# A change to a kernel

A Trainium2 kernel in raw Bass. Each change is traced through the code before it is run; then its result is given, and at the end why.

## The inputs

From the reference program:

~~~python
kernel_name = 'mk_decoder_preln_d1_seqx_r8_65db7a'
~~~

The reference program's inputs, by name, type and shape:

~~~text
x: float32 [16, 64, 512]
ctx_4096: float32 [16, 64, 512]
L0_attn_w_q: float32 [512, 4096]
L0_attn_w_k: float32 [512, 1024]
L0_attn_w_v: float32 [512, 1024]
L0_attn_w_o: float32 [4096, 512]
L0_attn_w_lq: float32 [512, 128]
L0_attn_w_lk: float32 [128, 4096]
L0_attn_w_lv: float32 [512, 4096]
L0_attn_w_lo: float32 [4096, 512]
L0_xattn_Wq: float32 [512, 64]
L0_xattn_Wk: float32 [512, 64]
L0_xattn_Wv: float32 [512, 64]
L0_xattn_Wo: float32 [64, 512]
L0_xattn_bo: float32 [64]
L0_xattn_g: float32 [1, 64, 1]
L0_ffn_w_gate: float32 [1376, 512]
L0_ffn_w_up: float32 [1376, 512]
L0_ffn_w_down: float32 [512, 1376]
L0_ffn_ri_in: int32 [512]
L0_ffn_ri_mid: int32 [1376]
~~~

## The kernel

This version passes the check below. Parts that the changes do not touch are left out, as marked.

~~~python
from contextlib import ExitStack
import numpy as np
import concourse.bass as bass
from concourse import mybir
P = 128
BATCH, SEQ, DM = 16, 64, 512
TOK = BATCH * SEQ
NT = TOK // P
KT = DM // P
HEADS, KVH, HD = 32, 8, 128
GROUP = HEADS // KVH
HB = 2 * GROUP
# ... lines 13 to 18 left out
FF = 1376
FT = -(-FF // P)
QB16 = 16
TINY = 1e-8
ROUND = 1.5 * 2.0 ** 23
ALU = mybir.AluOpType
ACT = mybir.ActivationFunctionType
AX = mybir.AxisListType
# ... lines 27 to 33 stand in the diff
    c[:, C_ID:C_ID + P] = np.eye(P, dtype=np.float32)
    inv = (np.float32(1.0) / np.float32(10000.0) ** (np.arange(0, HD, 2, dtype=np.float32) / np.float32(HD)))
    freq = np.outer(np.arange(SEQ, dtype=np.float32), inv.astype(np.float32)).astype(np.float32)
    cos, sin = np.cos(freq).T, np.sin(freq).T
    c[0:64, C_COS:C_COS + SEQ] = cos / WS
    c[64:128, C_COS:C_COS + SEQ] = cos / WS
    c[0:64, C_SIN:C_SIN + SEQ] = -sin / WS
    c[64:128, C_SIN:C_SIN + SEQ] = sin / WS
    q = np.arange(P) % SEQ
    c[:, C_MASK:C_MASK + SEQ] = np.where(np.arange(SEQ)[None, :] <= q[:, None], 0.0, -1e30)
# ... lines 44 to 50 stand in the diff
class Chain:
    def __init__(self, engine, sem):
        self.engine, self.sem, self.base, self.n = engine, sem, 0, 0
    def link(self, instruction):
        self.mark(instruction)
        self.wait()
    def mark(self, instruction):
        self.n += 1
        instruction.then_inc(self.sem, 1)
    def wait(self):
        self.engine.wait_ge(self.sem, self.base + self.n)
    def enter(self, start, it, per_body):
        self.base, self.n = it * per_body + start, 0
def layernorm_tile(nc, X, st, t):
    return nc.vector.bn_stats(st[:, t, :], X[:, t, :])
def layernorm_finish(chain, nc, st, mv, rs):
    chain.wait()
    for t in range(NT):
        chain.mark(nc.vector.bn_aggr(mv[:, t, :], st[:, t, :]))
    chain.wait()
    return nc.vector.tensor_scalar(rs[:, :], mv[:, :, 1], EPS, None, ALU.add)
def layernorm_stats(dve, chain, nc, X, st, mv, rs, loaded=None):
    for t in range(NT):
        if loaded:
            dve.wait_ge(loaded[t], 16)
        chain.mark(layernorm_tile(nc, X, st, t))
    return layernorm_finish(chain, nc, st, mv, rs)
# ... lines 78 to 105 left out
def attention_phase(nc, X, const, const_in, x_loaded, x_in, w_q, w_k, w_v, w_o, w_lq, w_lk, w_lv, w_lo,
                    idx_in, idx_mid, ri_in_cols, ri_mid_cols, ri_mid_last, wT_blocks, wdT_blocks, scratch, scratch_d,
                    u_stored, sem):
    with ExitStack() as ctx:
        def sb(name, shape, dt=F32):
            return ctx.enter_context(nc.sbuf_tensor(name, shape, dt))
        def ps(name, shape, dt=F32):
            return ctx.enter_context(nc.psum_tensor(name, shape, dt))
        ident = const[:, C_ID:C_ID + P]
# ... lines 115 to 121 left out
        st = u_scale[:, :, :].rearrange("p u b -> p (u b)")[:, 0:6 * NT].rearrange("p (t s) -> p t s", s=6)
        mv = u_rec[:, :, :].rearrange("p u b -> p (u b)")[:, 0:2 * NT].rearrange("p (t s) -> p t s", s=2)
        rs = u_rec[:, :, :].rearrange("p u b -> p (u b)")[:, 2 * NT:3 * NT]
        NW = 2 * KT + 1
        w_raw = sb("w_raw", [P, 2, NW, P])
        w16 = sb("w16", [P, 2, 2, NW, P], F16)
# ... lines 128 to 147 left out
        xn = s_sb[:, :, :].rearrange("p a b -> p (a b)").rearrange("p (a b) -> p a b", a=2)
# ... lines 149 to 169 left out
        PJ = [ps(f"PJ{i}", [P, HALF]) for i in range(2)]
        S = ps("S", [P, 2 * NT, SEQ])
        S_flat = S[:, :, :].rearrange("p a b -> p (a b)")
        TBS = ps("TB", [P, 2, 4, P])
        TB = [TBS[:, i] for i in range(2)]
# ... lines 175 to 181 left out
        const_loaded, wlq_loaded = sem("const_loaded"), sem("wlq_loaded")
        w_loaded = [sem("w_loaded0"), sem("w_loaded1")]
        kv_loaded, o_loaded = sem("kv_loaded"), sem("o_loaded")
        dve_own = sem("dve_own")
        var_ready, root_ready, xn_ready = sem("var_ready"), sem("root_ready"), sem("xn_ready")
        xt_psum, xt_hi, xt_lo = sem("xt_psum"), sem("xt_hi"), sem("xt_lo")
        wlq_hi, wlq_lo, lq_psum, lq_hi, lq_lo = (sem(n) for n in ("wlq_hi", "wlq_lo", "lq_psum", "lq_hi", "lq_lo"))
        wt_hi, wt_lo, kv_hi, kv_lo, o_hi, o_lo = (sem(n) for n in ("wt_hi", "wt_lo", "kv_hi", "kv_lo", "o_hi", "o_lo"))
        pj_full, pj_free = sem("pj_full"), sem("pj_free")
        q_roped, lk_roped, k_roped = sem("q_roped"), sem("lk_roped"), sem("k_roped")
        s_full, shifted, exp_done, p_ready = sem("s_full"), sem("shifted"), sem("exp_done"), sem("p_ready")
        t_full, t_free = sem("t_full"), sem("t_free")
        b_full, a_hi, a_lo = sem("b_full"), sem("a_hi"), sem("a_lo")
        out_full, x_added = sem("out_full"), sem("x_added")
        p_low, value_low = sem("p_low"), sem("value_low")
        idx_loaded, u_in, u_full, u_copied = sem("idx_loaded"), sem("u_in"), sem("u_full"), sem("u_copied")
        u_max, u_scaled, rec_ready, u_ratio = sem("u_max"), sem("u_scaled"), sem("u_rec_ready"), sem("u_ratio")
        u_round, u_whole, u_quant, u_hi, u_lo = (sem(n) for n in ("u_round", "u_whole", "u_quant", "u_hi", "u_lo"))
# ... lines 200 to 213 left out
        block = ctx.enter_context(nc.Block())
        @block.sync
        def _(sp):
            def load_head(par, n):
                sp.dma_start(w_raw[:, par, 0:KT, :], wq_v[:, :, bass.ts(n, P)]).then_inc(w_loaded[par], 16)
                sp.dma_start(w_raw[:, par, KT, :], w_lk[:, bass.ts(n, P)]).then_inc(w_loaded[par], 16)
                sp.dma_start(w_raw[:, par, KT + 1:NW, :], wlv_v[:, :, bass.ts(n, P)]).then_inc(w_loaded[par], 16)
            def load_kv(g):
                sp.dma_start(kv_raw[:, 0:KT, :], wk_v[:, :, bass.ts(g, P)]).then_inc(kv_loaded, 16)
                sp.dma_start(kv_raw[:, KT:, :], wv_v[:, :, bass.ts(g, P)]).then_inc(kv_loaded, 16)
            def load_o(g):
                for part, src in enumerate((wo_v, wlo_v)):
                    sp.dma_start(o_raw[:, part], src[:, bass.ts(g, GROUP), :]).then_inc(o_loaded, 16)
            for t in range(NT):
                sp.dma_start(X[:, t, :], x_in[t * P:(t + 1) * P, :]).then_inc(x_loaded[t], 16)
            sp.dma_start(wlq_raw[:, :, :], w_lq.rearrange("(k p) n -> p k n", p=P)).then_inc(wlq_loaded, 16)
            load_kv(0)
            load_head(0, 0)
            load_head(1, 1)
            load_o(0)
            def body(it, first, last):
                for h in range(HB):
                    if not (last and h >= HB - 2):
                        sp.wait_ge(wt_hi, it * HB + h + 1)
                        sp.wait_ge(wt_lo, it * HB + h + 1)
                        load_head(h % 2, it * HB + h + 2)
                    g = h // 4
                    if h % 4 == 0 and not (last and g == 1):
                        sp.wait_ge(kv_hi, it * 2 + g + 1)
                        sp.wait_ge(kv_lo, it * 2 + g + 1)
                        load_kv(it * 2 + g + 1)
                    if h % 4 == 1 and not (first and g == 0):
                        sp.wait_ge(o_lo, 2 * (it * 2 + g))
                        load_o(it * 2 + g)
            body(0, True, False)
            with sp.Fori(1, ITERS - 1) as it:
                body(it, False, False)
            body(ITERS - 1, False, True)
        @block.gpsimd
        def _(pool):
            pool.dma_start(idx_in[:, :], ri_in_cols).then_inc(idx_loaded, 16)
            pool.dma_start(idx_mid[:, 0:FT - 1], ri_mid_cols).then_inc(idx_loaded, 16)
            pool.dma_start(idx_mid[0:rows_of(FT - 1), FT - 1:FT], ri_mid_last).then_inc(idx_loaded, 16)
            pool.wait_ge(idx_loaded, 48)
            def gather(p):
                d = PAIRS[p]
                if p >= 1:
                    pool.wait_ge(u_lo, p)
                for u in range(2):
                    for k, i in enumerate(d.tiles):
                        if d.down:
                            n = rows_of(i)
                            out, idx, table = unit_in[0:n, u, k, :], idx_mid[0:n, i:i + 1], wdT_blocks[d.o + u]
                        else:
                            out, idx, table = unit_in[:, u, k, 0:d.n], idx_in[:, i:i + 1], wT_blocks[u][d.i]
                        pool.indirect_dma_start(out=out, out_offset=None, in_=table[:, :],
                                                in_offset=bass.IndirectOffsetOnAxis(ap=idx, axis=0)).then_inc(u_in, 16)
            def store(p):
                d = PAIRS[p]
                pool.wait_ge(u_lo, p + 1)
                for u in range(2):
                    if d.down:
                        r = slice((d.o + u) * P, (d.o + u + 1) * P)
                        pool.dma_start(scratch_d[r, :, DM * d.c:DM * d.c + d.w], unit16[:, u, :, 0:d.w]).then_inc(u_stored, 16)
# ... lines 278 to 298 left out
        def _(act):
# ... lines 300 to 339 left out
            def take(base, k, dst, scale, extra=None):
                act.wait_ge(pj_full, base + k + 1)
                src = PJ[k % 2][:, :]
                if len(dst.shape) == 3:
                    src = src.rearrange("p (t d) -> p t d", d=HD)
# ... lines 345 to 418 left out
        def _(dve):
# ... lines 420 to 490 left out
            def unit_scales(p):
                d = PAIRS[p]
                dve.wait_ge(u_full, p + 1)
                for u in d.parts:
                    ins = nc.vector.tensor_reduce(d.per_block(u_rec, u), d.columns(TBW, u), AX.X, ALU.max,
                                                  apply_absolute_value=True)
# ... lines 497 to 584 left out
        def _(pe):
# ... lines 586 to 744 left out
def cross_phase(nc, X, const, const_in, gather_rows, ctx_loaded, ctx_in, ctxT_in, WqT, WkT, Wv, WoT, bo, gain, sem):
    with ExitStack() as stack:
        def sb(name, shape, dt=F32):
            return stack.enter_context(nc.sbuf_tensor(name, shape, dt))
        def ps(name, shape, dt=F32):
            return stack.enter_context(nc.psum_tensor(name, shape, dt))
        CH = SEQ
        XH, XD = 8, 64
        HID = XH * XD
        JT = HID // P
        NN = DM // P
        ident = const[:, C_ID:C_ID + P]
# ... lines 757 to 759 left out
        st = sb("x_st", [P, NT, 6])
        mv = sb("x_mv", [P, NT, 2])
        rs = sb("x_rs", [P, NT])
        xn = sb("x_xn", [P, DM])
# ... lines 764 to 767 left out
        w16 = sb("x_w16", [P, 2, 2, HID], F16)
# ... lines 769 to 793 left out
        TB = [ps(f"x_TB{i}", [P, 4, P]) for i in range(2)]
        GB = ps("x_GB", [P, DM])
# ... lines 796 to 802 left out
        block = stack.enter_context(nc.Block())
        @block.sync
        def _(sp):
            sp.dma_start(w_raw[0:64, 0, :], WqT).then_inc(s["wqk_loaded"], 16)
            sp.dma_start(w_raw[64:128, 0, :], WqT).then_inc(s["wqk_loaded"], 16)
            sp.dma_start(w_raw[0:64, 1, :], WkT).then_inc(s["wqk_loaded"], 16)
            sp.dma_start(w_raw[64:128, 1, :], WkT).then_inc(s["wqk_loaded"], 16)
            for t in range(NT):
                sp.dma_start(ctx_raw[:, t, :], ctx_in[t * P:(t + 1) * P, :]).then_inc(ctx_loaded[t], 16)
                if t == 0:
                    sp.dma_start(wv_sb[:, :, :], Wv.rearrange("(h e) c -> e h c", e=XD)).then_inc(s["wvo_loaded"], 16)
                    sp.dma_start(wo_sb[:, :, :], WoT.rearrange("(h e) c -> e h c", e=XD)).then_inc(s["wvo_loaded"], 16)
            for r in range(2):
                sp.dma_start(bo_sb[64 * r:64 * r + 64, :], bo.rearrange("(c o) -> c o", o=1)).then_inc(s["small_loaded"], 16)
                sp.dma_start(g_raw[64 * r:64 * r + 64, :], gain.rearrange("a c o -> (a c) o")).then_inc(s["small_loaded"], 16)
            sp.dma_start(const_x[:, :], const_in[:, C_ONES:C_END]).then_inc(s["const2"], 16)
            def load_ct(par, b):
                src = ctxT_in[bass.ds(b, 1), :, :].rearrange("o (k p) c -> p (o k) c", p=P)
                sp.dma_start(ct[:, par], src).then_inc(ct_loaded[par], 16)
            load_ct(0, 0)
            load_ct(1, 1)
            with sp.Fori(0, NT - 1) as it:
                for par in range(2):
                    sp.wait_ge(s["g_full"], it * 2 + par + 1)
                    load_ct(par, it * 2 + par + 2)
        @block.scalar
        def _(act):
            def copy(dst, src, scale=1.0):
                return nc.scalar.activation(dst, src, ACT.Copy, scale=scale)
# ... lines 832 to 917 left out
        def _(pool):
            def norm(n, par, half):
                pool.wait_ge(s["qrec_ready"], n * 2 + half + 1)
                c = slice(2 * half, 2 * half + 2)
                v3 = qs[:, par, c, :].rearrange("p a (h d) -> p (a h) d", d=XD)
                r3 = qsum[:, par, c, :].rearrange("p a h -> p (a h)").unsqueeze(2).to_broadcast([P, 2 * XH, XD])
                nc.gpsimd.tensor_tensor(v3, v3, r3, ALU.mult).then_inc(s["q_normed"], 1)
            def context_low(n):
                t, r = divmod(n, 2)
                a, b = slice(64 * r, 64 * r + 64), slice(64 - 64 * r, 128 - 64 * r)
                pool.wait_ge(s["cs_hi"], n + 1)
                nc.gpsimd.tensor_tensor(CS[b, n, :], ctx_raw[a, t, :], CS[a, n, :], ALU.subtract).then_inc(s["cs_lo"], 1)
                pool.wait_ge(s["cs_lo"], n + 1)
            for n in range(2):
                context_low(n)
            norm(0, 0, 0)
            norm(0, 0, 1)
            pool.wait_ge(s["q_normed"], 2)
            context_low(2)
            context_low(3)
            for i in range(4):
                norm(1 + i // 2, 1 - i // 2, i % 2)
                pool.wait_ge(s["q_normed"], 3 + i)
                for n in range(3 * i + 4, 3 * i + 7):
                    context_low(n)
            for n in range(3, BATCH):
                norm(n, n % 2, 0)
                norm(n, n % 2, 1)
                gather_rows(pool, range(2 * (n - 3), min(2 * (n - 2), 2 * FT)))
        @block.vector
        def _(dve):
# ... lines 949 to 960 left out
            def x_low(t):
                dve.wait_ge(s["xn_ready"], t + 1)
                for r in range(2):
                    a, b = slice(64 * r, 64 * r + 64), slice(64 - 64 * r, 128 - 64 * r)
                    dve.wait_ge(s["xs_hi"], 2 * t + r + 1)
                    nc.vector.tensor_tensor(row(XS[b, bass.ds(2 * t + r, 1), :]), xn[a, :],
                                            row(XS[a, bass.ds(2 * t + r, 1), :]), ALU.subtract).then_inc(s["xs_lo"], 1)
            def k_max(n, par, j):
                dve.wait_ge(s["k_full"], n * JT + j + 1)
                own.link(nc.vector.tensor_reduce(kmax[:, par, j:j + 1], KB[j % 2][:, :], AX.X, ALU.max))
                nc.vector.tensor_scalar(knmax[:, par, j:j + 1], kmax[:, par, j:j + 1], -1 / WS, None,
                                        ALU.mult).then_inc(s["kneg_ready"], 1)
            def q_shift(n, par, i):
# ... lines 974 to 976 left out
                nc.vector.tensor_tensor(qs[:, par, i, :].rearrange("p (h d) -> p h d", d=XD), v3,
                                        qmax[:, i, :].unsqueeze(2).to_broadcast([P, XH, XD]),
                                        ALU.subtract).then_inc(s["q_free"], 1)
# ... lines 980 to 986 left out
            for t in range(NT):
                if t == 3:
                    dve.wait_ge(s["wqk_hi"], 1)
                    nc.vector.scalar_tensor_tensor(w16[:, :, 1, :], w_raw[:, :, :], WS, w16[:, :, 0, :],
                                                   ALU.mult, ALU.subtract).then_inc(s["wqk_lo"], 1)
                own.mark(layernorm_tile(nc, X, st, t))
            layernorm_finish(own, nc, st, mv, rs).then_inc(s["var_ready"], 1)
            k_max(0, 0, 0)
            k_max(0, 0, 1)
            dve.wait_ge(s["root_ready"], 1)
# ... lines 997 to 1069 left out
            own.wait()
        @block.tensor
        def _(pe):
# ... lines 1073 to 1187 left out
                broadcast(t)
SPLIT = 128
FP8_MAX = 448.0
GSCALE = 448.0 * 6.0
# ... lines 1192 to 1211 stand in the diff
            if m < 2:
                return BB[b % NB][:, :, :, 0:n], w16[:, m, :, :, i * P:i * P + n]
            return (BB[b % NB][0:n].rearrange("p a k c -> p a (k c)"), wd16[0:n, :, i, :])
# ... lines 1215 to 1233 stand in the diff
                            ins = nc.tensor.transpose(BB[b % NB][:, a, k, 0:n], halves[m][0:n, i, a, k * P:(k + 1) * P],
                                                      ident16[0:n, 0:n])
                        else:
# ... lines 1237 to 1269 stand in the diff
    own.link(nc.vector.tensor_tensor(y, y, m, ALU.add))
# ... lines 1271 to 1277 stand in the diff
        def ps(name, shape, dt=F32):
            return stack.enter_context(nc.psum_tensor(name, shape, dt))
        ident = const[:, C_ID:C_ID + P]
        NB = DM // QB16
        NBH = FF // QB16
        ON = (DM - SPLIT) // QB16
        OH = (FF - SPLIT) // QB16
# ... lines 1285 to 1298 stand in the diff
        rec = sb("f_rec", [P, NB])
        xq = sb("f_xq", [P, DM])
        mm = sb("f_mm", [P, 2, FF])
        m_shift = sb("f_m_shift", [P, 1])
        m2 = sb("f_m2", [P, SPLIT])
        A16 = sb("f_A16", [P, 2, KT, TOK], F16)
# ... lines 1305 to 1312 stand in the diff
        hfloor = sb("f_hfloor", [P, 1])
        gm = sb("f_gm", [P, 3])
        hs = sb("f_hs", [P, 3, NT, NBH])
        h_split = sb("f_h_split", [P, NT, SPLIT])
        o_amax = sb("f_o_amax", [P, 3, SPLIT // QB16])
        res = sb("f_res", [P, SPLIT])
        hq = sb("f_hq", [P, FF])
        hT = sb("f_hT", [P, 2, FT, P], F16)
        M_FLOOR = R4 * 2.0 ** -6
        TB = [ps(f"f_TB{i}", [P, 4, P]) for i in range(3)]
# ... lines 1323 to 1337 stand in the diff
                    .then_inc(s["y_stored"], 16)
            sp.wait_ge(s["y_stored"], 16 * NT)
# ... lines 1340 to 1347 stand in the diff
                own.link(nc.gpsimd.tensor_tensor(xq[:, :], xq[:, :], mm[:, 0, 0:DM], ALU.add))
                own.link(nc.gpsimd.tensor_tensor(xq[:, :], xq[:, :], mm[:, 0, 0:DM], ALU.subtract))
                nc.gpsimd.tensor_tensor(blocks(xq[:, :]), blocks(xq[:, :]), spread(scale[:, :], P, NB), ALU.mult)\
                    .then_inc(s["xq_rounded"], 1)
            pool.wait_ge(s["hmax_ready"], 1)
            nc.gpsimd.partition_all_reduce(hall[:, :], h1[:, :], P, RMAX).then_inc(s["hall_ready"], 1)
        @block.scalar
# ... lines 1355 to 1366 stand in the diff
            def body(t, last):
                for c in range(NC):
                    if c == NC - 1 and not last:
                        high(t + 1)
# ... lines 1371 to 1383 left out
            for t in range(NT):
                if t + 1 < NT:
                    magnitude(t + 1)
                for c in range(3):
                    act.wait_ge(s["ht_full"], t * 3 + c + 1)
                    for n, w, lo in transposed_parts(c):
                        ins = copy(hT[0:n, 0, lo:lo + w, :], TB[c][0:n, lo - 4 * c:lo - 4 * c + w, :])
                    ins.then_inc(s["ht_hi"], 1)
        @block.vector
# ... lines 1393 to 1416 stand in the diff
                own.link(nc.vector.tensor_scalar(dst_s, amax_, 1 / FP8_MAX, floor_, ALU.mult, ALU.max))
                own.link(nc.vector.reciprocal(dst_r, dst_s))
            def second(rest, floor_):
                nb = SPLIT // QB16
                own.link(nc.vector.tensor_reduce(o_amax[:, 0, :], blocks(rest), AX.X, ALU.max,
                                                 apply_absolute_value=True))
                scales(o_amax[:, 1, :], o_amax[:, 2, :], o_amax[:, 0, :], floor_)
                own.link(nc.vector.tensor_tensor(blocks(rest), blocks(rest), spread(o_amax[:, 2, :], P, nb), ALU.mult))
                round_fp8(nc, own, rest, m2[:, :])
                own.link(nc.vector.tensor_tensor(blocks(rest), blocks(rest), spread(o_amax[:, 1, :], P, nb), ALU.mult))
            def a_lo(t):
                dve.wait_ge(s["a_hi"], t + 1)
# ... lines 1429 to 1438 stand in the diff
            def token_rounding():
                own.link(nc.vector.tensor_scalar(mm[:, 0, 0:DM].bitcast(I32), xq[:, :].bitcast(I32), EXPONENT, None,
                                                 ALU.bitwise_and))
                nc.vector.tensor_scalar(mm[:, 0, 0:DM], mm[:, 0, 0:DM], 2.0 ** -6, R4, ALU.max, ALU.mult)\
# ... lines 1443 to 1449 stand in the diff
                    .then_inc(s["aq_ready"], 1)
            token_ratios(0)
            token_rounding()
# ... lines 1453 to 1456 left out
            def hidden(t, c):
# ... lines 1458 to 1461 left out
                nc.vector.scalar_tensor_tensor(ht, gate[:, c % 2, :], 0.5 / WS / WS, UA[c % 2][:, 0:CW],
                                               ALU.mult, ALU.mult).then_inc(s["gu_free"], 1)
            def largest(t, c):
                dve.wait_ge(s["gu_free"], t * NC + c + 3)
                hb = H[:, bass.ds(t, 1), (c - 1) * CW:(c + 1) * CW].rearrange("p o (b e) -> p (o b) e", e=QB16)
                nc.vector.tensor_reduce(row(hmax[:, bass.ds(t, 1), (c - 1) * CW // QB16:(c + 1) * CW // QB16]),
                                        hb, AX.X, ALU.max, apply_absolute_value=True).then_inc(s["max_ready"], 1)
# ... lines 1469 to 1490 left out
            nc.vector.tensor_reduce(h1[:, :], hmax[:, :, :], AX.XY, ALU.max).then_inc(s["hmax_ready"], 1)
# ... lines 1492 to 1498 left out
            nc.vector.tensor_scalar(hs[:, 2], hs[:, 0], gm[:, 1:2], None, ALU.mult).then_inc(s["scales_ready"], 1)
# ... lines 1500 to 1516 left out
            def quantise(t):
# ... lines 1518 to 1530 left out
                nc.vector.scalar_tensor_tensor(hq[:, FF - SPLIT:], res[:, :], gm[:, 1:2], hq[:, FF - SPLIT:],
                                               ALU.mult, ALU.add).then_inc(s["hq_ready"], 1)
# ... lines 1533 to 1540 left out
                quantise(t)
            x_add(NT - 2)
            h_lo(NT - 1)
            x_add(NT - 1)
# ... lines 1545 to 1576 stand in the diff
                    pe.wait_ge(s["gu_free"], t * NC + c + 1)
                    for m, bank in enumerate((GA[c % 2], UA[c % 2])):
                        for k in range(KT):
                            for q, (a, b) in enumerate(PASSES):
# ... lines 1581 to 1597 left out
            def down_product(t, first):
# ... lines 1599 to 1601 left out
                for i in range(FT):
                    n = rows_of(i)
                    for q, (a, b) in enumerate(PASSES):
                        ins = nc.tensor.matmul(YB[:, :], hT[0:n, a, i, :], wd16[0:n, b, i, :],
                                               start=(i == 0 and q == 0), stop=(i == FT - 1 and q == 2))
                ins.then_inc(s["y_full"], 1)
            for t in range(NT):
# ... lines 1609 to 1616 stand in the diff
            return ctx.enter_context(nc.semaphore(name))
        tile_loaded = [sem(f"tile_loaded{t}") for t in range(NT)]
        X = ctx.enter_context(nc.sbuf_tensor("X", [P, NT, DM], F32))
        const = ctx.enter_context(nc.sbuf_tensor("const", [P, C_COMMON], F32))
        idx_in = ctx.enter_context(nc.sbuf_tensor("p_idx_in", [P, KT], I32))
        idx_mid = ctx.enter_context(nc.sbuf_tensor("p_idx_mid", [P, FT], I32))
        u_stored = sem("u_stored")
        attention_phase(nc, X, const, const_in, tile_loaded, x_in, w_q, w_k, w_v, w_o, w_lq, w_lk, w_lv, w_lo,
                        idx_in, idx_mid, ri_in_cols, ri_mid_cols, ri_mid_last, wT_blocks, wdT_blocks, scratch, scratch_d,
                        u_stored, sem)
        gathered = ctx.enter_context(nc.sbuf_tensor("p_gathered", [P, 2, FT * DM], F32))
        halves = [gathered[:, m, :].bitcast(F16).rearrange("p (i a k) -> p i a k", i=FT, a=2) for m in range(2)]
        g_mid = [sem("p_g_mid0"), sem("p_g_mid1")]
        def gather_rows(pool, which):
            pool.wait_ge(u_stored, 32 * len(PAIRS))
            for m, i in (divmod(j, FT) for j in which):
                n = rows_of(i)
                pool.indirect_dma_start(
                    out=halves[m][0:n, i].rearrange("p a k -> p (a k)"), out_offset=None, in_=scratch[m][:, :],
# ... lines 1636 to 1648 stand in the diff
    nc = bacc.Bacc("TRN2", target_bir_lowering=False, num_devices=1)
    arrays, args = {}, []
    def give(name, a):
        a = np.ascontiguousarray(a)
        arrays[name] = a
        args.append(nc.dram_tensor(name, a.shape, mybir.dt.from_np(a.dtype), kind="ExternalInput").ap())
# ... lines 1655 to 1667 left out
    for n, flip in (("Wq", True), ("Wk", True), ("Wv", False), ("Wo", True), ("bo", False), ("g", False)):
        a = np.asarray(inputs["L0_xattn_" + n])
        give("x_" + n, a.T if flip else a)
    args.append([give_blocks(n, np.asarray(inputs["L0_ffn_" + n]).T, P) for n in ("w_gate", "w_up")])
# ... lines 1672 to 1678 stand in the diff
    args.append(nc.dram_tensor("out", (TOK, DM), F32, kind="ExternalOutput").ap())
    decoder_layer(nc, *args)
    r = run_bass_kernel_spmd(nc, [arrays], core_ids=[0])
    return r.results[0]["out"].reshape(BATCH, SEQ, DM)
~~~

## The check

Each version is built for the chip and then run in the instruction-level simulator with its race detector on. The run must end, and the outputs must be finite and agree with the reference within bounds. A version can fail by a data race, a semaphore race, a deadlock, NaN or inf, wrong values, a read of memory that it has not written, or a refusal by the build. The simulator fills memory that was never written with NaN and refuses most reads of bytes that still belong to an earlier tile.

## Change 1, to the kernel above

~~~diff
--- before.py
+++ after.py
@@ -27,7 +27,7 @@
 F32 = mybir.dt.float32
 F16 = mybir.dt.float16
 I32 = mybir.dt.int32
-C_ID, C_COS, C_SIN, C_MASK, C_ONES, C_PICK, C_IOTA, C_END = 0, 128, 192, 256, 320, 352, 480, 484
+C_ID, C_COS, C_SIN, C_MASK, C_ONES, C_PICK, C_END = 0, 128, 192, 256, 320, 352, 480
 C_COMMON = C_ONES
 def shape_constants():
     c = np.zeros((P, C_END), np.float32)
@@ -44,7 +44,6 @@
     p = np.arange(P)
     c[:, C_ONES:C_ONES + 32] = (p[:, None] // 64 == np.arange(32)[None, :] % 2)
     c[:, C_PICK:C_PICK + P] = (p[:, None] % 32 == p[None, :] // 64)
-    c[:, C_IOTA:C_IOTA + KT] = p[:, None] + P * np.arange(KT)[None, :]
     return c
 def row(ap):
     return ap.rearrange("p o n -> p (o n)")
@@ -1192,20 +1191,38 @@
 R4 = 1.5 * 2.0 ** 20
 EXPONENT = 0x7F800000
 RMAX = bass.bass_isa.ReduceOp.max
-def weight_phase(nc, X, st, mv, rs, const, w16, wd16, halves, g_mid, scratch_d, sem):
+def weight_phase(nc, X, XP, g1, gall, const, w16, wd16, halves, idx_in, g_mid, scratch_d, scratch_x, sem):
     with ExitStack() as stack:
         def sb(name, shape, dt=F32):
             return stack.enter_context(nc.sbuf_tensor(name, shape, dt))
         def ps(name, shape, dt=F32):
             return stack.enter_context(nc.psum_tensor(name, shape, dt))
-        NB = 8
+        NB, NX, HT = 4, 2, NT // 2
         ident = const[:, C_ID:C_ID + P]
         ident16 = sb("p_ident16", [P, P], F16)
+        st = sb("p_st", [P, NT, 6])
+        mv = sb("p_mv", [P, NT, 2])
+        rs = sb("p_rs", [P, NT])
+        gmax = sb("p_gmax", [P, NT])
+        down16 = sb("p_down16", [P, 2, KT, FF], F16)
+        xn = sb("p_xn", [P, NX, DM])
+        xT = sb("p_xT", [P, NX, KT, P])
+        xg = sb("p_xg", [P, 2, KT, HT * P])
         BB = [ps(f"p_BB{i}", [P, 2, KT, P], F16) for i in range(NB)]
+        TB = [ps(f"p_TB{i}", [P, KT, P]) for i in range(NX)]
+        GB = [ps(f"p_GB{i}", [P, KT, P]) for i in range(NX)]
         var_ready, root_ready, own_sem, id_ready = sem("p_var_ready"), sem("p_root_ready"), sem("p_own"), sem("p_id_ready")
         b_full, b_act, b_dve, down_loaded = sem("p_b_full"), sem("p_b_act"), sem("p_b_dve"), sem("p_down_loaded")
-        down16 = sb("p_down16", [P, 2, KT, FF], F16)
+        xn_ready, xt_full, xt_ready, gmax_ready = sem("p_xn_ready"), sem("p_xt_full"), sem("p_xt_ready"), sem("p_gmax_ready")
+        xp_full, xp_read, gall_ready = sem("p_xp_full"), sem("p_xp_read"), sem("p_gall_ready")
+        x_stored = [[sem(f"p_x_stored{h}{r}") for r in range(NX)] for h in range(2)]
+        x_gathered = [sem("p_x_gathered0"), sem("p_x_gathered1")]
         BACK = [(m, i) for m in range(2) for i in range(FT)] + [(2, i) for i in range(FT)]
+        FIRST = 6
+        def on_dve(b):
+            return b >= FIRST and (b - FIRST) % 5 in (0, 2, 3)
+        def read_before(b):
+            return len([1 for q in range(b + 1) if on_dve(q) == on_dve(b)])
         def back_banks(b):
             m, i = BACK[b]
             n = rows_of(i)
@@ -1215,19 +1232,37 @@
         block = stack.enter_context(nc.Block())
         @block.sync
         def _(sp):
-            for o in range(KT):
-                sp.dma_start(down16[:, :, o, :], scratch_d[o * P:(o + 1) * P, :, :]).then_inc(down_loaded, 16)
+            for t in range(NT):
+                h, c = divmod(t, HT)
+                if t == 2:
+                    for o in range(KT):
+                        sp.dma_start(down16[:, :, o, :], scratch_d[o * P:(o + 1) * P, :, :]).then_inc(down_loaded, 16)
+                sp.wait_ge(xt_ready, t + 1)
+                sp.dma_start(scratch_x[h].rearrange("(k p) n -> p k n", p=P)[:, :, c * P:(c + 1) * P], xT[:, t % NX])\
+                    .then_inc(x_stored[h][t % NX], 16)
+        @block.gpsimd
+        def _(pool):
+            for h in range(2):
+                for r in range(NX):
+                    pool.wait_ge(x_stored[h][r], 16 * HT // NX)
+                for k in range(KT):
+                    pool.indirect_dma_start(
+                        out=xg[:, h, k, :], out_offset=None, in_=scratch_x[h][:, :],
+                        in_offset=bass.IndirectOffsetOnAxis(ap=idx_in[:, k:k + 1], axis=0)).then_inc(x_gathered[h], 16)
+            pool.wait_ge(gmax_ready, 1)
+            nc.gpsimd.partition_all_reduce(gall[:, :], g1[:, :], P, RMAX).then_inc(gall_ready, 1)
+            pool.wait_ge(gall_ready, 1)
         @block.tensor
         def _(pe):
-            pe.wait_ge(id_ready, 1)
-            for b, (m, i) in enumerate(BACK):
+            def back(b):
+                m, i = BACK[b]
                 n = rows_of(i)
                 if m < 2:
                     pe.wait_ge(g_mid[m], 16 * FT)
                 else:
                     pe.wait_ge(down_loaded, 16 * KT)
                 if b >= NB:
-                    pe.wait_ge(b_dve if b % 2 else b_act, (b - NB) // 2 + 1)
+                    pe.wait_ge(b_dve if on_dve(b - NB) else b_act, read_before(b - NB))
                 for a in range(2):
                     for k in range(KT):
                         if m < 2:
@@ -1237,33 +1272,89 @@
                             ins = nc.tensor.transpose(BB[b % NB][0:n, a, k, :], down16[:, a, k, i * P:i * P + n],
                                                       ident16[:, :])
                 ins.then_inc(b_full, 1)
+            def feature_rows(t):
+                pe.wait_ge(xn_ready, t + 1)
+                if t >= NX:
+                    pe.wait_ge(xt_ready, t - NX + 1)
+                for k in range(KT):
+                    ins = nc.tensor.transpose(TB[t % NX][:, k, :], xn[:, t % NX, k * P:(k + 1) * P], ident)
+                ins.then_inc(xt_full, 1)
+            def token_rows(t):
+                h, c = divmod(t, HT)
+                pe.wait_ge(x_gathered[h], 16 * KT)
+                if t >= NX:
+                    pe.wait_ge(xp_read, t - NX + 1)
+                for k in range(KT):
+                    ins = nc.tensor.transpose(GB[t % NX][:, k, :], xg[:, h, k, c * P:(c + 1) * P], ident)
+                ins.then_inc(xp_full, 1)
+            pe.wait_ge(id_ready, 1)
+            for b in range(FIRST):
+                back(b)
+            for t in range(NT):
+                feature_rows(t)
+                back(FIRST + 2 * t)
+                back(FIRST + 2 * t + 1)
+            for b in range(FIRST + 2 * NT, len(BACK) - 4):
+                back(b)
+            for t in range(HT):
+                token_rows(t)
+                back(len(BACK) - 4 + t)
+            for t in range(HT, NT):
+                token_rows(t)
         @block.scalar
         def _(act):
-            nc.scalar.activation(ident16[:, :], ident, ACT.Copy).then_inc(id_ready, 1)
-            for b in range(0, len(BACK), 2):
-                bank, dst = back_banks(b)
-                act.wait_ge(b_full, b + 1)
-                nc.scalar.activation(dst, bank, ACT.Copy).then_inc(b_act, 1)
-                if b == 12:
-                    act.wait_ge(var_ready, 1)
-                    nc.scalar.activation(rs[:, :], rs[:, :], ACT.Sqrt).then_inc(root_ready, 1)
+            def copy(dst, src):
+                return nc.scalar.activation(dst, src, ACT.Copy)
+            def back(b):
+                if not on_dve(b):
+                    bank, dst = back_banks(b)
+                    act.wait_ge(b_full, b + 1)
+                    copy(dst, bank).then_inc(b_act, 1)
+            copy(ident16[:, :], ident).then_inc(id_ready, 1)
+            for b in range(FIRST):
+                back(b)
+            act.wait_ge(var_ready, 1)
+            nc.scalar.activation(rs[:, :], rs[:, :], ACT.Sqrt).then_inc(root_ready, 1)
+            for t in range(NT):
+                act.wait_ge(xt_full, t + 1)
+                if t >= NX:
+                    act.wait_ge(x_stored[(t - NX) // HT][t % NX], 16 * ((t - NX) % HT // NX + 1))
+                copy(xT[:, t % NX], TB[t % NX][:, :, :]).then_inc(xt_ready, 1)
+                back(FIRST + 2 * t)
+                back(FIRST + 2 * t + 1)
+            for b in range(FIRST + 2 * NT, len(BACK) - 4):
+                back(b)
+            for t in range(NT):
+                act.wait_ge(xp_full, t + 1)
+                copy(XP[:, t, :], GB[t % NX][:, :, :].rearrange("p k n -> p (k n)")).then_inc(xp_read, 1)
+                if t < HT:
+                    back(len(BACK) - 4 + t)
         @block.vector
         def _(dve):
             own = Chain(dve, own_sem)
-            tiles = list(range(NT))
-            for b in range(1, len(BACK), 2):
-                while tiles and b < 10:
-                    own.mark(layernorm_tile(nc, X, st, tiles.pop(0)))
-                    if len(tiles) % 2 == 0:
-                        break
-                bank, dst = back_banks(b)
-                dve.wait_ge(b_full, b + 1)
-                nc.vector.tensor_copy(dst, bank).then_inc(b_dve, 1)
-                if b == 9:
-                    assert not tiles
-                    layernorm_finish(own, nc, st, mv, rs).then_inc(var_ready, 1)
+            def back(b):
+                if on_dve(b):
+                    bank, dst = back_banks(b)
+                    dve.wait_ge(b_full, b + 1)
+                    nc.vector.tensor_copy(dst, bank).then_inc(b_dve, 1)
+            layernorm_stats(dve, own, nc, X, st, mv, rs).then_inc(var_ready, 1)
             dve.wait_ge(root_ready, 1)
             own.link(nc.vector.reciprocal(rs[:, :], rs[:, :]))
+            for t in range(NT):
+                if t >= NX:
+                    dve.wait_ge(xt_full, t - NX + 1)
+                nc.vector.tensor_scalar(xn[:, t % NX, :], X[:, t, :], mv[:, t, 0:1], rs[:, t:t + 1],
+                                        ALU.subtract, ALU.mult).then_inc(xn_ready, 1)
+                if t >= 1:
+                    back(FIRST + 2 * t - 2)
+                    back(FIRST + 2 * t - 1)
+                dve.wait_ge(xn_ready, t + 1)
+                own.mark(nc.vector.tensor_reduce(gmax[:, t:t + 1], xn[:, t % NX, :], AX.X, ALU.max,
+                                                 apply_absolute_value=True))
+            own.wait()
+            nc.vector.tensor_reduce(g1[:, :], gmax[:, :], AX.X, ALU.max).then_inc(gmax_ready, 1)
+            for b in range(FIRST + 2 * NT - 2, len(BACK)):
+                back(b)
 def round_fp8(nc, own, y, m):
     own.link(nc.vector.tensor_scalar(m.bitcast(I32), y.bitcast(I32), EXPONENT, None, ALU.bitwise_and))
     own.link(nc.vector.tensor_scalar(m, m, 2.0 ** -6, R4, ALU.max, ALU.mult))
@@ -1271,7 +1362,7 @@
     own.link(nc.vector.tensor_tensor(y, y, m, ALU.subtract))
 def transposed_parts(c):
     return [(P, 4, 4 * c)] if c < 2 else [(P, FT - 9, 8), (rows_of(FT - 1), 1, FT - 1)]
-def feed_forward_phase(nc, X, st, mv, rs, const, const_in, space, w16, wd16, ri_in, out, sem):
+def feed_forward_phase(nc, X, XP, gall, const, space, w16, wd16, out, sem):
     with ExitStack() as stack:
         def sb(name, shape, dt=F32):
             return stack.enter_context(nc.sbuf_tensor(name, shape, dt))
@@ -1285,14 +1376,6 @@
         CW = 344
         NC = FF // CW
         assert NC * CW == FF
-        iota = sb("f_iota", [P, KT])
-        ri_raw = sb("f_ri", [P, DM], I32)
-        rif = sb("f_rif", [P, DM])
-        hot = sb("f_hot", [P, KT, DM])
-        xn = sb("f_xn", [P, 2, DM])
-        gmax = sb("f_gmax", [P, NT])
-        g1 = sb("f_g1", [P, 1])
-        gall = sb("f_gall", [P, 1])
         floor = sb("f_floor", [P, 1])
         amax = sb("f_amax", [P, NB])
         scale = sb("f_scale", [P, NB])
@@ -1305,8 +1388,6 @@
         th = sb("f_th", [P, 2, CW])
         gate = sb("f_gate", [P, 2, CW])
         H = space.rearrange("p m n -> p (m n)")[:, 0:NT * FF].rearrange("p (t n) -> p t n", t=NT)
-        xT = [H[:, t, 0:DM].rearrange("p (k c) -> p k c", c=P) for t in range(NT)]
-        XP = slice(DM, 2 * DM)
         hmax = sb("f_hmax", [P, NT, NBH])
         h1 = sb("f_h1", [P, 1])
         hall = sb("f_hall", [P, 1])
@@ -1323,15 +1404,13 @@
         GA = [ps(f"f_GA{i}", [P, DM]) for i in range(2)]
         UA = [ps(f"f_UA{i}", [P, DM]) for i in range(2)]
         YB = ps("f_YB", [P, DM])
-        names = ("idx const own hot_ready xn_ready xt_full xt_ready xp_full xp_read gmax_ready gall_ready "
+        names = ("own "
                  "aq_ready at_full a_hi a_lo gu_full th_ready gu_free hmax_ready hall_ready hq_ready ht_full ht_hi "
                  "ht_lo y_full y_read y_stored max_ready scales_ready e_ready m_ready mt_ready xq_rounded shift_ready pool_own").split()
         s = {n: sem("f_" + n) for n in names}
         block = stack.enter_context(nc.Block())
         @block.sync
         def _(sp):
-            sp.dma_start(ri_raw[:, :], ri_in.rearrange("(o n) -> o n", o=1).to_broadcast([P, DM])).then_inc(s["idx"], 16)
-            sp.dma_start(iota[:, :], const_in[:, C_IOTA:C_IOTA + KT]).then_inc(s["const"], 16)
             with sp.Fori(0, NT) as t:
                 sp.wait_ge(s["y_read"], t + 1)
                 sp.dma_start(out[bass.ts(t, P), :], X[:, bass.ds(t, 1), :].rearrange("p o n -> p (o n)"))\
@@ -1340,8 +1419,6 @@
         @block.gpsimd
         def _(pool):
             nc.gpsimd.memset(m_shift[:, :], -M_FLOOR).then_inc(s["shift_ready"], 1)
-            pool.wait_ge(s["gmax_ready"], 1)
-            nc.gpsimd.partition_all_reduce(gall[:, :], g1[:, :], P, RMAX).then_inc(s["gall_ready"], 1)
             own = Chain(pool, s["pool_own"])
             for t in range(NT):
                 pool.wait_ge(s["mt_ready"], t + 1)
@@ -1355,12 +1432,6 @@
         def _(act):
             def copy(dst, src, scale=1.0):
                 return nc.scalar.activation(dst, src, ACT.Copy, scale=scale)
-            for t in range(NT):
-                act.wait_ge(s["xt_full"], t + 1)
-                copy(xT[t], TB[t % 2][:, :, :]).then_inc(s["xt_ready"], 1)
-            for t in range(NT):
-                act.wait_ge(s["xp_full"], t + 1)
-                copy(H[:, t, XP], GA[t % 2][:, :]).then_inc(s["xp_read"], 1)
             def high(t):
                 act.wait_ge(s["at_full"], t + 1)
                 copy(A16[:, 0, :, bass.ts(t, P)], TB[0][:, :, :]).then_inc(s["a_hi"], 1)
@@ -1393,24 +1464,6 @@
         def _(dve):
             own = Chain(dve, s["own"])
             dve.sem_inc(s["gu_free"], 2)
-            for t in range(NT):
-                if t >= 2:
-                    dve.wait_ge(s["xt_full"], t - 1)
-                nc.vector.tensor_scalar(xn[:, t % 2, :], X[:, t, :], mv[:, t, 0:1], rs[:, t:t + 1],
-                                        ALU.subtract, ALU.mult).then_inc(s["xn_ready"], 1)
-                dve.wait_ge(s["xn_ready"], t + 1)
-                own.mark(nc.vector.tensor_reduce(gmax[:, t:t + 1], xn[:, t % 2, :], AX.X, ALU.max,
-                                                 apply_absolute_value=True))
-                if t == NT // 2:
-                    dve.wait_ge(s["idx"], 16)
-                    dve.wait_ge(s["const"], 16)
-                    own.link(nc.vector.tensor_copy(rif[:, :], ri_raw[:, :]))
-                    for k in range(KT):
-                        ins = nc.vector.tensor_scalar(hot[:, k, :], rif[:, :], iota[:, k:k + 1], None, ALU.is_equal)
-                    ins.then_inc(s["hot_ready"], 1)
-            own.wait()
-            nc.vector.tensor_reduce(g1[:, :], gmax[:, :], AX.X, ALU.max).then_inc(s["gmax_ready"], 1)
-            dve.wait_ge(s["gall_ready"], 1)
             own.link(nc.vector.tensor_scalar(floor[:, :], gall[:, :], 1 / GSCALE, TINY, ALU.mult, ALU.max))
             own.link(nc.vector.tensor_scalar(floor[:, :], floor[:, :], TINY, None, ALU.mult))
             def scales(dst_s, dst_r, amax_, floor_):
@@ -1429,10 +1482,9 @@
                 nc.vector.tensor_tensor(A16[:, 1, :, bass.ts(t, P)], TB[0][:, :, :], A16[:, 0, :, bass.ts(t, P)],
                                         ALU.subtract).then_inc(s["a_lo"], 1)
             def token_ratios(t):
-                dve.wait_ge(s["xp_read"], t + 1)
                 if not (type(t) is int and t == 0):
                     dve.wait_ge(s["at_full"], t)
-                xb = H[:, bass.ds(t, 1), XP].rearrange("p o (b e) -> p (o b) e", e=QB16)
+                xb = XP[:, bass.ds(t, 1), :].rearrange("p o (b e) -> p (o b) e", e=QB16)
                 own.link(nc.vector.tensor_reduce(amax[:, :], xb, AX.X, ALU.max, apply_absolute_value=True))
                 scales(scale[:, :], rec[:, :], amax[:, :], floor[:, :])
                 own.link(nc.vector.tensor_tensor(blocks(xq[:, :]), xb, spread(rec[:, :], P, NB), ALU.mult))
@@ -1443,7 +1495,7 @@
                     .then_inc(s["mt_ready"], 1)
             def token_products(t):
                 dve.wait_ge(s["xq_rounded"], t + 1)
-                own.link(nc.vector.tensor_tensor(res[:, :], row(H[:, bass.ds(t, 1), 2 * DM - SPLIT:2 * DM]),
+                own.link(nc.vector.tensor_tensor(res[:, :], row(XP[:, bass.ds(t, 1), DM - SPLIT:DM]),
                                                  xq[:, DM - SPLIT:], ALU.subtract))
                 second(res[:, :], floor[:, :])
                 nc.vector.tensor_tensor(xq[:, DM - SPLIT:], xq[:, DM - SPLIT:], res[:, :], ALU.add)\
@@ -1545,32 +1597,12 @@
         @block.tensor
         def _(pe):
             PASSES = ((0, 0), (0, 1), (1, 0))
-            for t in range(NT):
-                pe.wait_ge(s["xn_ready"], t + 1)
-                if t >= 2:
-                    pe.wait_ge(s["xt_ready"], t - 1)
-                for k in range(KT):
-                    ins = nc.tensor.transpose(TB[t % 2][:, k, :], xn[:, t % 2, k * P:(k + 1) * P], ident)
-                ins.then_inc(s["xt_full"], 1)
-            def gather(t):
-                pe.wait_ge(s["xt_ready"], t + 1)
-                if t >= 2:
-                    pe.wait_ge(s["xp_read"], t - 1)
-                for k in range(KT):
-                    ins = nc.tensor.matmul(GA[t % 2][:, :], xT[t][:, k, :], hot[:, k, :],
-                                           start=(k == 0), stop=(k == KT - 1))
-                ins.then_inc(s["xp_full"], 1)
             def transpose_tokens(t):
                 pe.wait_ge(s["aq_ready"], t + 1)
                 for k in range(KT):
                     ins = nc.tensor.transpose(TB[0][:, k, :], xq[:, k * P:(k + 1) * P], ident)
                 ins.then_inc(s["at_full"], 1)
-            pe.wait_ge(s["hot_ready"], 1)
-            for t in range(NT):
-                gather(t)
-            pe.wait_ge(s["xt_ready"], NT)
             transpose_tokens(0)
-            pe.wait_ge(s["xp_read"], NT)
             def gate_up(t, last):
                 pe.wait_ge(s["a_lo"], t + 1)
                 for c in range(NC):
@@ -1609,8 +1641,9 @@
                 transpose_hidden(t)
                 down_product(t, t == 0)
 def decoder_layer(nc, const_in, x_in, ctx_in, ctxT_in, w_q, w_k, w_v, w_o, w_lq, w_lk, w_lv, w_lo,
-                  x_WqT, x_WkT, x_Wv, x_WoT, x_bo, x_g, wT_blocks, wdT_blocks, ri_in, ri_in_cols, ri_mid_cols, ri_mid_last, out):
+                  x_WqT, x_WkT, x_Wv, x_WoT, x_bo, x_g, wT_blocks, wdT_blocks, ri_in_cols, ri_mid_cols, ri_mid_last, out):
     scratch = [nc.dram_tensor(f"scratch{m}", (FF, 2 * DM), F16, kind="Internal").ap() for m in range(2)]
+    scratch_x = [nc.dram_tensor(f"scratch_x{h}", (DM, TOK // 2), F32, kind="Internal").ap() for h in range(2)]
     scratch_d = nc.dram_tensor("scratch_d", (DM, 2, FF), F16, kind="Internal").ap()
     with ExitStack() as ctx:
         def sem(name):
@@ -1636,13 +1669,13 @@
                     in_offset=bass.IndirectOffsetOnAxis(ap=idx_mid[0:n, i:i + 1], axis=0)).then_inc(g_mid[m], 16)
         cross_phase(nc, X, const, const_in, gather_rows, tile_loaded, ctx_in, ctxT_in, x_WqT, x_WkT, x_Wv, x_WoT,
                     x_bo, x_g, sem)
-        st = ctx.enter_context(nc.sbuf_tensor("f_st", [P, NT, 6], F32))
-        mv = ctx.enter_context(nc.sbuf_tensor("f_mv", [P, NT, 2], F32))
-        rs = ctx.enter_context(nc.sbuf_tensor("f_rs", [P, NT], F32))
+        XP = ctx.enter_context(nc.sbuf_tensor("f_XP", [P, NT, DM], F32))
+        g1 = ctx.enter_context(nc.sbuf_tensor("f_g1", [P, 1], F32))
+        gall = ctx.enter_context(nc.sbuf_tensor("f_gall", [P, 1], F32))
         w16 = ctx.enter_context(nc.sbuf_tensor("w16_ffn", [P, 2, 2, KT, FF], F16))
         wd16 = ctx.enter_context(nc.sbuf_tensor("wd16_ffn", [P, 2, FT, DM], F16))
-        weight_phase(nc, X, st, mv, rs, const, w16, wd16, halves, g_mid, scratch_d, sem)
-        feed_forward_phase(nc, X, st, mv, rs, const, const_in, gathered[:, :, :], w16, wd16, ri_in, out, sem)
+        weight_phase(nc, X, XP, g1, gall, const, w16, wd16, halves, idx_in, g_mid, scratch_d, scratch_x, sem)
+        feed_forward_phase(nc, X, XP, gall, const, gathered[:, :, :], w16, wd16, out, sem)
 def kernel(**inputs):
     import concourse.bacc as bacc
     from concourse.bass_utils import run_bass_kernel_spmd
@@ -1672,7 +1705,6 @@
     args.append(give_blocks("w_down", np.asarray(inputs["L0_ffn_w_down"]).T, P))
     ri_in, ri_mid = np.asarray(inputs["L0_ffn_ri_in"]), np.asarray(inputs["L0_ffn_ri_mid"])
     whole = (FT - 1) * P
-    give("ri_in", ri_in)
     give("ri_in_cols", ri_in.reshape(KT, P).T)
     give("ri_mid_cols", ri_mid[:whole].reshape(FT - 1, P).T)
     give("ri_mid_last", ri_mid[whole:].reshape(FF - whole, 1))
~~~

### Trace

1. Hunks in order, no judgement.
 - Constants: `C_IOTA` and its four columns go; `C_END` becomes 480.
 - `weight_phase`: `NB` 8 to 4. New banks `TB`, `GB` (two each). New SBUF `st, mv, rs, gmax, xn, xT, xg`. New semaphores for the x path; new split `on_dve`/`read_before`.
 - Weight SP: stores `xT` to `scratch_x`, with `down16` loads at t=2. Pool: 8 indirect gathers, then the all-reduce. PE, ACT and DVE: interleaved `back`, `feature_rows`, `token_rows`.
 - `feed_forward_phase`: one-hot path, `xn`, `gmax`, `gall`, `xT`, the H slice `XP` and ten semaphores go. `XP` becomes a tensor `[P, NT, DM]`.
 - `decoder_layer`/`kernel`: `scratch_x`, `f_XP`, `f_g1`, `f_gall` added; `ri_in` argument dropped.

2. Constants. `const_x[:, :]` is loaded from `const_in[:, C_ONES:C_END]`, now 160 columns. Its allocation lies in left-out lines, so its width expression is unseen. The load of the iota columns into `iota[:, :]` is removed.

3. PSUM. `BB` is 2·4·128·2 B = 2048 B, one bank, times 4. `TB` and `GB` are 4·128·4 = 2048 B, two each. 4+2+2 = 8 banks, exactly the 8 that exist. No two tensors share a bank.

4. SBUF in the weight phase, per partition: gathered 45056, X 16384, XP 16384, const 1280, w16 44032, wd16 22528, down16 22016, xn 4096, xT 4096, xg 16384, ident16 256, small ones about 400. The total is about 192,900 B, well under the roughly 208 KiB usable. In feed-forward the removed `ri_raw`, `rif`, `hot`, `xn` sum to 2048+2048+8192+4096 = 16384, which equals the new `XP`; no growth.

5. Bank reuse in `back`. `BACK` has 33 entries. DVE takes b = 6, 8, 9, 11, 13, 14, 16, 18, 19, 21, 23, 24, 26, 28, 29, 31; ACT takes the rest. PE at b=4 waits `b_act >= read_before(0) = 1`. At b=10 the previous user is 6: `b_dve >= 1`. At b=11 it is 7: ACT has read 0..5 and 7, so `b_act >= 7`. At b=32 it is 28, a DVE block, the fourteenth in the list, so `b_dve >= 14`. Each semaphore is raised by one engine in block order, so a count names a particular read. Closed.

6. Does every engine visit the same blocks? PE: 0..5, 6..21 in the t loop, 22..28, then 29..32. ACT: the same ranges. DVE: at t=1..7 `back(6)`..`back(19)`, then `range(20, 33)`; it owns none below 6. All 33 are covered once.

7. Deadlock, start. Of ACT's bank reads, PE's blocks 0..5 need only 0 and 1. ACT finishes 0..5, then waits `var_ready`, which DVE raises without needing PE. DVE waits `root_ready`; ACT gives it. At t=0, `xn_ready` 1 lets PE do `feature_rows(0)`, then block 6 (needs ACT read 2) and 7 (read 3). DVE at t=1 writes xn(1) first and only then waits for block 6. At t=2 PE needs `xn_ready` 3; DVE waits `xt_full >= 1`, already raised; PE block 10 needs DVE read 6, done at t=1.

8. Deadlock, middle and end. At general t PE needs reads of blocks 2t+2 and 2t+3. DVE has done them at iteration t-1, ACT at t-2. DVE at t=7 waits `xt_full >= 6` and reads 18, 19, which PE issues after `feature_rows(6)`. After the loop DVE drains 20..32. PE runs 22..28, then `token_rows(0)` waits `x_gathered[0] >= 64`. Pool needs only the first four stores. ACT's tail order (`xp_full`, copy, `back(29+t)`) matches PE's. No cycle.

9. `x_stored` counts. Stores t=0,2 go to [0][0]; 1,3 to [0][1]; 4,6 to [1][0]; 5,7 to [1][1]. ACT waits: t=2 gives 16·(0%4//2+1)=16; t=4 gives index [0][0] and 16·(2//2+1)=32; t=6 gives [1][0] and 16; t=7 gives [1][1] and 16. Pool waits `16 * HT // NX` = 32. Could two DMAs in flight fill one 16? The Trainium skill's DMA page warns of exactly that. Here store 2 is issued only after `xt_ready >= 3`, and ACT raises it after its wait for store 0's full 16. At most one per semaphore is in flight. Store 6 waits the same way for store 4. Closed.

10. `x_gathered[h]` takes four DMAs but is waited only at 16·4 = 64, all of them. `down_loaded` is waited at 64, first at b=22. The loads are issued by SP at t=2, after `xt_ready` 2, which needs no down block. `g_mid` waits are unchanged.

11. Values of the gather. `xT[p,k,c]` is xn[token c, 128k+p], and the DRAM view `(k p) n -> p k n` puts it in row 128k+p. `idx_in[p,k] = ri_in[128k+p]`, so `xg[p,h,k,:]` is feature ri_in[128k+p] for 512 tokens. The transpose gives `GB[token,k,p]`, flattened to column 128k+p: xn[token, ri_in[j]]. The removed one-hot product gave the same. t=5 gives h=1, c=1, both in store and in `token_rows`. `idx_in` is allocated in the outer context and was waited for on Pool by `idx_loaded, 48`.

12. `xn` overwrite. DVE writes xn(t) after `xt_full >= t-1`, so PE's transposes of t-2 are done. DVE's own reduce of t-2 reads the slot too; it is only marked. Before the write DVE waited `xn_ready >= t` for an instruction issued after that reduce, and the skill calls VectorE strict FIFO. Closed. The reduce itself waits `xn_ready, t + 1`; `rs` is linked after the reciprocal; `mv` is waited inside `layernorm_finish`.

13. `TB` and `GB` reuse: `xt_ready >= t-1` and `xp_read >= t-1` hold PE off until ACT has read. ACT and PE are then on different banks. Operands: fp32 transposes into fp32 banks; Pool touches only SBUF and DRAM.

14. Phase boundary. Is `XP` complete when DVE reads it in the next block? The last two `xp_read` increments have no waiter. The last `b_act` and `b_dve` increments, for the writes of `wd16` by ACT and DVE at the end of the weight phase, have no waiter either, in both versions, so the exit likely orders finished compute work. Pool waits `gall_ready` explicitly. All new DMAs have full-count waits: stores by Pool, gathers by PE, so freed `xT` and `xg` bytes are quiet.

15. Feed-forward. `token_ratios` loses `xp_read`, whose writer is now in the earlier block. The slice `XP[..., DM-SPLIT:DM]` equals the old columns 2·DM-SPLIT..2·DM less DM. `transpose_tokens(0)` waits `aq_ready`. `GA` is first written by `gate_up` after `a_lo` and `gu_free`, with no earlier reader in this block. Every printed user of the ten dropped names is gone. Semaphores grow by 13-10 = 3.

16. Weighing. No fault was found. The riskiest new access is the indirect read of `scratch_x` against the SP stores, closed by `pool.wait_ge(x_stored[h][r], 16 * HT // NX)` with one store per semaphore in flight. Remaining doubt lies in left-out lines such as the width of `const_x`. The forecast is a pass.

Verdict before the run: it passes the check (chance of passing: 88 in 100).

### Result

The version passed the check. It also gave the right result on a Trainium2 chip.

## Why change 1 passed

A near version failed with a semaphore race:

~~~text
SemaphoreRace: Activation (I-17954) waits for semaphore $221 p_x_stored0 >= 16, which can be met by SP (I-17458) (incremented it to 16) and also by SP (I-17460) (incremented it to 32): on hardware the wait may pass after either.
~~~

From that version to this one:

~~~diff
--- before.py
+++ after.py
@@ -1216,5 +1216,6 @@
         xn_ready, xt_full, xt_ready, gmax_ready = sem("p_xn_ready"), sem("p_xt_full"), sem("p_xt_ready"), sem("p_gmax_ready")
         xp_full, xp_read, gall_ready = sem("p_xp_full"), sem("p_xp_read"), sem("p_gall_ready")
-        x_stored, x_gathered = [sem("p_x_stored0"), sem("p_x_stored1")], [sem("p_x_gathered0"), sem("p_x_gathered1")]
+        x_stored = [[sem(f"p_x_stored{h}{r}") for r in range(NX)] for h in range(2)]
+        x_gathered = [sem("p_x_gathered0"), sem("p_x_gathered1")]
         BACK = [(m, i) for m in range(2) for i in range(FT)] + [(2, i) for i in range(FT)]
         FIRST = 6
@@ -1239,9 +1240,10 @@
                 sp.wait_ge(xt_ready, t + 1)
                 sp.dma_start(scratch_x[h].rearrange("(k p) n -> p k n", p=P)[:, :, c * P:(c + 1) * P], xT[:, t % NX])\
-                    .then_inc(x_stored[h], 16)
+                    .then_inc(x_stored[h][t % NX], 16)
         @block.gpsimd
         def _(pool):
             for h in range(2):
-                pool.wait_ge(x_stored[h], 16 * HT)
+                for r in range(NX):
+                    pool.wait_ge(x_stored[h][r], 16 * HT // NX)
                 for k in range(KT):
                     pool.indirect_dma_start(
@@ -1317,5 +1319,5 @@
                 act.wait_ge(xt_full, t + 1)
                 if t >= NX:
-                    act.wait_ge(x_stored[(t - NX) // HT], 16 * ((t - NX) % HT + 1))
+                    act.wait_ge(x_stored[(t - NX) // HT][t % NX], 16 * ((t - NX) % HT // NX + 1))
                 copy(xT[:, t % NX], TB[t % NX][:, :, :]).then_inc(xt_ready, 1)
                 back(FIRST + 2 * t)
~~~

The easiest place to break is the reuse of the two `xT` slots. ACT overwrites slot t % 2 at t = 2, so store 0 must have finished reading it, while store 1 may still be in flight.

In the near version both stores raised `x_stored[0]`, and ACT waited for 16·((2-2)%4+1) = 16. The message names that wait on `p_x_stored0 >= 16`, and two SP instructions that take the semaphore to 16 and to 32. They are likely stores 0 and 1. SP issues store 1 after `sp.wait_ge(xt_ready, t + 1)`, which says nothing about store 0 having landed.

The deciding rule comes from the message and from the Trainium skill's DMA page. Each engine of a DMA adds its own +1, so two DMAs in flight on one semaphore can fill a count before the first has finished. The page asks for one semaphore per in-flight slot.

The passing version does this with `.then_inc(x_stored[h][t % NX], 16)`. Stores 0 and 2 share [0][0]. Store 2 follows `xt_ready` 3, which ACT raises only after waiting for the full 16 of store 0. Stores 4 and 6 on [1][0] are ordered the same way, as are the odd pairs. Pool then waits for 16·4//2 = 32 on each semaphore before it gathers.

The trace in hindsight. The forecast was right. Step 9 decided it: it worked out the four semaphores and ACT's counts 16, 32, 16, 16, and asked whether two DMAs in flight could fill one 16, which is the near version's failure. The pass settles two doubts: the unprinted width of `const_x` in step 2 does no harm, and the block exit that step 14 inferred from both versions does cover the last `xp_read` increments and `XP`. The chip run agrees in its result. Step 14 rested on that inference and step 2 on left-out lines.

To carry over. When a change adds DMA stores from a rotating buffer, check for each wait that every increment of its semaphore which it does not count is ordered after that wait or after the increments it counts. One semaphore per slot, with the next store on it issued only after a wait for the full count of the previous one, is one way to get this.
